# Four-stage graph network: convolution, relation, sage and attention layers over edges

A Trainium2 kernel in raw Bass, and a series of changes to it. Each change is traced through the code, then its result is given.

Edges are placed by destination tile into records, and `phase_visits` turns the record chunks into 416 visits, each pairing a chunk of 128 edges with one of 25 node tiles. In `phase_edges` indirect DMAs gather source rows into `c.gat`, the vector engine builds one-hot matrices in `c.sel`, the tensor engine multiplies the two into `c.psum[j]`, and the vector engine adds each product into the tile of `c.acc` that the visit names. Groups of eight visits alternate between two rings of buffers inside hardware loops. Each `Count` pairs a semaphore with a Python number `n`, and a phase forms its wait thresholds from the value of `n` that it reads at its start, such as `add0`. The layers run one after another through blocks for linear maps, normalisation, relation tables and attention scores.

## The inputs

The reference program's inputs, by name, type and shape:

~~~text
x: float32 [3125, 256]
src: int32 [50000]
dst: int32 [50000]
edge_type_200: int32 [50000]
edge_type_8: int32 [50000]
L0_gnn_W1: float32 [256, 256]
L0_gnn_b1: float32 [256]
L0_gnn_W2: float32 [256, 256]
L0_gnn_b2: float32 [256]
L0_gnn_W3: float32 [256, 256]
L0_gnn_b3: float32 [256]
L1_gnn_weight: float32 [8, 256, 256]
L1_gnn_gamma: float32 [256]
L1_gnn_beta: float32 [256]
L2_gnn_W0_self: float32 [256, 256]
L2_gnn_W0_neigh: float32 [256, 256]
L2_gnn_b0: float32 [256]
L2_gnn_W1_self: float32 [256, 256]
L2_gnn_W1_neigh: float32 [256, 256]
L2_gnn_b1: float32 [256]
L2_gnn_W2_self: float32 [256, 256]
L2_gnn_W2_neigh: float32 [256, 256]
L2_gnn_b2: float32 [256]
L3_gnn_rel_emb: float32 [200, 256]
L3_gnn_weight_neighbor: float32 [256, 256]
L3_gnn_a: float32 [768, 1]
L3_gnn_W3: float32 [768, 768]
L3_gnn_loop_weight: float32 [256, 256]
L3_gnn_evolve_loop_weight: float32 [256, 256]
~~~

## The kernel

This version passes the check below. Parts that the changes do not touch are left out, as marked.

~~~python
import concourse.bass as bass
from concourse import mybir
from contextlib import ExitStack
F32 = mybir.dt.float32
BF16 = mybir.dt.bfloat16
I32 = mybir.dt.int32
ALU = mybir.AluOpType
ACT = mybir.ActivationFunctionType
AX = mybir.AxisListType
P = 128
N = 3125
D = 256
E = 50000
NT = -(-N // P)
LAST = N - (NT - 1) * P
NC = -(-E // P)
EP = NC * P
NREL = 8
R = 200
EPS = 1e-5
PAD_DST = 8000
NI = NC + NT
NIP = 512
GRP = 8
NG = NI // GRP
UN = 5
assert NG % 4 == 0 and NT % UN == 0
class Count:
    def __init__(self, ctx, nc, name):
        self.sem = ctx.enter_context(nc.semaphore(name))
# ... lines 31 to 34 left out
    def inc(self, ins, times=1):
        ins.then_inc(self.count.sem, 1)
        self.count.n += times
    def wait(self):
        self.eng.wait_ge(self.count.sem, self.count.n)
    def step(self, ins):
        self.inc(ins)
        self.wait()
class Core:
    pass
def allocate(nc, ctx, c):
    def sb(name, shape, dt=F32):
        return ctx.enter_context(nc.sbuf_tensor(name, shape, dt))
# ... lines 48 to 73 left out
    c.psum = [ctx.enter_context(nc.psum_tensor(f"bank{k}", [P, 512], F32)) for k in range(8)]
# ... lines 75 to 105 left out
    c.rec = nc.dram_tensor("edge_records", [EP, 4], I32, kind="Internal").ap()
    c.rtab = nc.dram_tensor("relation_table", [NT * P * NREL, D], F32, kind="Internal").ap()
    c.ltab = nc.dram_tensor("scored_table", [NT * P, D + 4], F32, kind="Internal").ap()
    c.tab = nc.dram_tensor("row_table", [NT * P, D], F32, kind="Internal").ap()
def phase_constants_and_planes(nc, c, p):
# ... lines 111 to 113 left out
    with nc.Block() as block:
# ... lines 115 to 128 left out
        def _(sp):
            sp.wait_ge(c.s_pool.sem, pool0 + 4)
            for k, (name, plane) in enumerate(planes):
                src = c.ins[name]
                sp.dma_start(plane[0:whole, :], src[0:whole * NC].rearrange("(p j) -> p j", j=NC)
                             ).then_inc(c.s_load.sem, 16)
                sp.dma_start(plane[whole:whole + 1, 0:E - whole * NC],
                             src[whole * NC:E].rearrange("(o j) -> o j", o=1)).then_inc(c.s_load.sem, 16)
            sp.dma_start(c.x[:, 0:NT - 1, :], c.ins["x"][0:(NT - 1) * P, :].rearrange("(t p) d -> p t d", p=P)
                         ).then_inc(c.s_load.sem, 16)
            sp.dma_start(c.x[0:LAST, NT - 1, :], c.ins["x"][(NT - 1) * P:N, :]).then_inc(c.s_load.sem, 16)
# ... lines 140 to 159 left out
        def _(pe):
            pe.wait_ge(c.s_dve.sem, c.s_dve.n)
            nc.tensor.matmul(c.psum[0][:, 0:NT + 1], p.lower[:, :], p.cnt[:, :], start=True, stop=True)
            nc.tensor.matmul(c.psum[1][:, 0:NT + 1], c.ones[:, :], p.cnt[:, :], start=True, stop=True
                             ).then_inc(c.s_pe.sem, 1)
# ... lines 165 to 167 left out
    with nc.Block() as block:
        pe1 = c.s_pe.n
        @block.vector
        def _(dve):
# ... lines 172 to 184 left out
            ch.inc(v.tensor_copy(p.place_i[:, :], p.place[:, :]))
            for k, plane in enumerate((p.src, p.dst, p.et8, p.et200)):
                ch.inc(v.tensor_copy(p.rec_sb[:, :, k], plane[:, :]))
            ch.step(v.tensor_tensor(p.off[:, :], p.place[:, :], p.edge_no[:, :], ALU.not_equal))
            ch.step(v.tensor_reduce(p.moved[:, 0:1], p.off[:, :], AX.X, ALU.add))
        @block.tensor
        def _(pe):
            pe.wait_ge(c.s_dve.sem, c.s_dve.n)
            nc.tensor.matmul(c.psum[2][:, 0:1], c.ones[:, :], p.moved[:, 0:1], start=True, stop=True
                             ).then_inc(c.s_pe.sem, 1)
    c.s_pe.n += 1
    with nc.Block() as block:
        dve1, pool1 = c.s_dve.n, c.s_pool.n
        @block.vector
        def _(dve):
            ch = Chain(dve, c.s_dve)
            ch.step(nc.vector.tensor_scalar(p.flag[:, 0:1], c.psum[2][:, 0:1], 1.0, None, ALU.min))
        @block.gpsimd
        def _(pool):
# ... lines 204 to 211 left out
            with pool.Else():
                with pool.Fori(0, NC) as j:
                    nc.gpsimd.tensor_copy(p.one_place[:, 0:1], p.place_i[:, bass.ds(j, 1)])
                    nc.gpsimd.tensor_copy(p.one_rec[:, :], p.rec_sb[:, bass.ds(j, 1), :]
                                          .rearrange("p o k -> p (o k)")).then_inc(c.s_rec.sem, 1)
                    pool.wait_ge(c.s_rec.sem, j + 1)
                    nc.gpsimd.tensor_tensor(p.spare[:, 0:1], p.place_i[:, 0:1], p.place_i[:, 0:1], ALU.add)
                    nc.gpsimd.indirect_dma_start(c.rec, bass.IndirectOffsetOnAxis(p.one_place[:, 0:1], 0),
                                                 p.one_rec[:, :], None).then_inc(c.s_scat.sem, 16)
                    pool.wait_ge(c.s_scat.sem, j * 16 + 16)
def phase_visits(nc, c, p):
    NQ = NIP // P
    NLO = 17
# ... lines 225 to 227 left out
    with nc.Block() as block:
        @block.gpsimd
        def _(pool):
            ch = Chain(pool, c.s_pool)
            ch.inc(nc.gpsimd.memset(p.last_dst[:, :], 0))
            ch.inc(nc.gpsimd.iota(p.visit_no[:, :], [[1, NIP]], base=0, channel_multiplier=0,
                                  allow_small_or_imprecise_dtypes=True))
            ch.inc(nc.gpsimd.iota(p.chunk_no[:, :], [[P, NQ]], base=0, channel_multiplier=1,
                                  allow_small_or_imprecise_dtypes=True))
        @block.sync
        def _(sp):
            sp.wait_ge(c.s_pool.sem, pool0 + 1)
            ends = c.rec.rearrange("(j e) k -> j (e k)", e=P)
            with nc.allow_non_contiguous_dma(reason="one word per chunk"):
                for q in range(NQ):
                    rows = P if q < NQ - 1 else tail
                    sp.dma_start(p.last_dst[0:rows, q:q + 1], ends[q * P:q * P + rows, 4 * (P - 1) + 1:4 * (P - 1) + 2]
                                 ).then_inc(c.s_load.sem, 16)
        @block.vector
        def _(dve):
            ch = Chain(dve, c.s_dve)
            v = nc.vector
            ch.step(v.tensor_single_scalar(p.hi_i[:, :], p.dst[:, :], P - 1, ALU.bitwise_and))
            ch.step(v.tensor_copy(p.lo[:, :], p.hi_i[:, :]))
            def onehots(g, slot):
                return v.tensor_tensor(p.lo_hot[:, slot, :, :],
# ... lines 254 to 301 left out
        def _(pe):
            pe.wait_ge(c.s_dve.sem, c.s_dve.n)
            for q in range(NQ):
                ins = nc.tensor.matmul(c.psum[0][:, :], c.ones[:, :], p.gone[:, q, :],
                                       start=q == 0, stop=q == NQ - 1)
            ins.then_inc(c.s_pe.sem, 1)
# ... lines 308 to 310 left out
        def _(dve):
            ch = Chain(dve, c.s_dve)
            v = nc.vector
            ch.step(v.tensor_scalar(p.chunk_row[:, :], c.psum[0][:, :], float(NC - 1), None, ALU.min))
            ch.step(v.tensor_tensor(p.tile_f[:, :], p.visit_no[:, :], p.chunk_row[:, :], ALU.subtract))
            ch.step(v.tensor_scalar(c.tile_row[:, :], p.tile_f[:, :], float(NT - 1), None, ALU.min))
        @block.tensor
        def _(pe):
            pe.wait_ge(c.s_dve.sem, c.s_dve.n)
            for q in range(NQ):
                ins = nc.tensor.transpose(c.psum[1][:, q * P:(q + 1) * P], p.chunk_row[:, q * P:(q + 1) * P],
                                          c.ident[:, :])
            ins.then_inc(c.s_pe.sem, 1)
# ... lines 324 to 327 left out
        def _(dve):
            ch = Chain(dve, c.s_dve)
            ch.step(nc.vector.tensor_copy(p.chunk_of[:, :], c.psum[1][:, 0:NQ * P:P]))
            dve.wait_ge(c.s_fetch.sem, 16 * NQ)
            for k in range(4):
                ch.inc(nc.vector.tensor_copy(p.fetched_f[:, :, k, :],
                                             p.fetched[:, :, :].rearrange("p q (e k) -> p q e k", k=4)[:, :, :, k]))
        @block.gpsimd
        def _(pool):
            pool.wait_ge(c.s_dve.sem, dve1 + 1)
            rows = c.rec.rearrange("(j e) k -> j (e k)", e=P)
            for q in range(NQ):
                nc.gpsimd.indirect_dma_start(p.fetched[:, q, :], None, rows,
                                             bass.IndirectOffsetOnAxis(p.chunk_of[:, q:q + 1], 0)
                                             ).then_inc(c.s_fetch.sem, 16)
        @block.tensor
        def _(pe):
            pe.wait_ge(c.s_dve.sem, c.s_dve.n)
            for k in range(4):
                for q in range(NQ):
                    ins = nc.tensor.transpose(c.psum[2 + k][:, q * P:(q + 1) * P], p.fetched_f[:, q, k, :],
                                              c.ident[:, :])
            ins.then_inc(c.s_pe.sem, 1)
    c.s_pe.n += 1
    with nc.Block() as block:
        @block.vector
        def _(dve):
            ch = Chain(dve, c.s_dve)
            v = nc.vector
            src, dst, et8, et200 = c.psum[2], c.psum[3], c.psum[4], c.psum[5]
            ch.inc(v.tensor_copy(c.col_src[:, :], src[:, :]))
            ch.inc(v.tensor_copy(c.col_et[:, :], et200[:, :]))
            ch.inc(v.tensor_copy(p.src_f[:, :], src[:, :]))
            ch.inc(v.tensor_copy(p.dst_f[:, :], dst[:, :]))
            ch.step(v.tensor_scalar(p.first_f[:, :], p.tile_f[:, :], float(P), None, ALU.mult))
            ch.inc(v.tensor_tensor(c.col_dst[:, :], p.dst_f[:, :], p.first_f[:, :], ALU.subtract))
            ch.step(v.tensor_scalar(p.src_f[:, :], p.src_f[:, :], float(NREL), None, ALU.mult))
            ch.step(v.tensor_tensor(p.src_f[:, :], p.src_f[:, :], et8[:, :], ALU.add))
            ch.step(v.tensor_copy(c.col_src8[:, :], p.src_f[:, :]))
def phase_rsqrt(nc, c, out, inp, n):
    dve0, act0 = c.s_dve.n, c.s_scaled.n
    root, sq = c.root[:, 0:n], c.root[:, n:2 * n]
    with nc.Block() as block:
        @block.scalar
        def _(act):
            nc.scalar.activation(root, inp[:, :], ACT.Sqrt).then_inc(c.s_scaled.sem, 1)
        @block.vector
        def _(dve):
            ch = Chain(dve, c.s_dve)
            v = nc.vector
            dve.wait_ge(c.s_scaled.sem, act0 + 1)
            ch.step(v.reciprocal(out[:, :], root))
            for _ in range(2):
                ch.step(v.tensor_tensor(sq, out[:, :], out[:, :], ALU.mult))
                ch.step(v.tensor_tensor(sq, sq, inp[:, :], ALU.mult))
                ch.step(v.tensor_scalar(sq, sq, -0.5, 1.5, ALU.mult, ALU.add))
                ch.step(v.tensor_tensor(out[:, :], out[:, :], sq, ALU.mult))
    c.s_scaled.n += 1
def prepare(nc, c):
    with ExitStack() as ctx:
        p = Core()
        def sb(name, shape, dt=F32):
            return ctx.enter_context(nc.sbuf_tensor(name, shape, dt))
        p.src, p.dst, p.et8, p.et200, p.hi_i, p.place_i = (
            sb("p_" + name, [P, NC], I32) for name in ("src", "dst", "et8", "et200", "hi_i", "place_i"))
        p.hi = sb("p_hi", [P, NC])
        p.lo = p.hi
        p.edge_no = sb("p_edge_no", [P, NC])
        p.part_no = sb("p_part_no", [P, 1])
        p.zero = sb("p_zero", [P, 1])
        p.lower = sb("p_lower", [P, P])
        p.inb = c.h[:, :, :].rearrange("p t d -> p (t d)")[:, 0:(NT + 1) * NC // 2].bitcast(BF16).rearrange(
            "p (t j) -> p t j", j=NC)
        p.run = c.acc[:, :, :].rearrange("p t d -> p (t d)")[:, 0:(NT + 1) * NC].rearrange(
            "p (t j) -> p t j", j=NC)
        p.before = sb("p_before", [P, NT + 2])
        p.cnt = sb("p_cnt", [P, NT + 1])
        p.base = sb("p_base", [P, NT + 2])
        p.corr = sb("p_corr", [P, NT + 1])
        p.place = sb("p_place", [P, NC])
        p.off = sb("p_off", [P, NC])
        p.rec_sb = c.xt2[:, :, :].rearrange("p s d -> p (s d)")[:, 0:4 * NC].bitcast(I32).rearrange("p (j k) -> p j k", k=4)
        p.moved = sb("p_moved", [P, 1])
        p.flag = sb("p_flag", [P, 1], I32)
        p.one_place = sb("p_one_place", [P, 1], I32)
        p.spare = sb("p_spare", [P, 1], I32)
        p.one_rec = sb("p_one_rec", [P, 4], I32)
        c.s_copied = Count(ctx, nc, "records_copied")
        c.s_rec = Count(ctx, nc, "record_staged")
        c.s_scat = Count(ctx, nc, "record_scattered")
        phase_constants_and_planes(nc, c, p)
        p.last_dst = sb("p_last_dst", [P, 4], I32)
        p.last_hi = sb("p_last_hi", [P, 4], I32)
        p.visit_no = sb("p_visit_no", [P, NIP])
        p.chunk_no = sb("p_chunk_no", [P, 4])
        p.past = sb("p_past", [P, 4])
        p.leave = sb("p_leave", [P, 4])
        hf = c.acc[:, :, :].rearrange("p t d -> p (t d)")
        p.lo_hot = hf[:, 0:2 * 17 * P // 2].bitcast(BF16).rearrange("p (s k n) -> p s k n", s=2, k=17)
        p.gone = hf[:, 0:4 * NIP].rearrange("p (q n) -> p q n", q=4)
        p.fetched = hf[:, 2048:4096].bitcast(I32).rearrange("p (q n) -> p q n", q=4)
        p.fetched_f = hf[:, 4096:6144].rearrange("p (q k e) -> p q k e", q=4, k=4)
        p.deg_loop = sb("p_deg_loop", [P, NT])
        p.chunk_row = c.xs[:, 0:2, :].rearrange("p s d -> p (s d)")
        p.tile_f = c.xs[:, 2:4, :].rearrange("p s d -> p (s d)")
        p.chunk_of = sb("p_chunk_of", [P, 4], I32)
        p.src_f = hf[:, 0:NIP]
        p.dst_f = hf[:, NIP:2 * NIP]
# ... lines 436 to 439 left out
def phase_edges(nc, c, table, index):
    st0, sel0, mm0, add0 = c.s_stage.n, c.s_sel.n, c.s_mm.n, c.s_add.n
    gat0 = [s.n for s in c.s_gat]
    with nc.Block() as block:
# ... lines 444 to 469 left out
        def _(dve):
# ... lines 471 to 475 left out
            def group(g, ring):
                tiles = [dve.value_load(c.tile_row[0:1, bass.ds(g * GRP + j, 1)], min_val=0, max_val=NT - 1)
                         for j in range(GRP)]
                for j in range(GRP):
                    onehot(g * GRP + (GRP + j), (1 - ring) * GRP + j)
                    dve.wait_ge(c.s_mm.sem, g * GRP + (mm0 + j + 1))
                    dve.wait_ge(c.s_add.sem, g * GRP + (add0 + j))
                    into = c.acc[:, bass.ds(tiles[j], 1), 0:D].rearrange("p o d -> p (o d)")
                    nc.vector.tensor_tensor(into, into, c.psum[j][:, 0:D], ALU.add).then_inc(c.s_add.sem, 1)
            with dve.Fori(0, NG // 2) as it:
                for ring in range(2):
                    group(it * 2 + ring, ring)
        @block.tensor
        def _(pe):
            def group(g, ring, turn, first):
                pe.wait_ge(c.s_sel.sem, g * GRP + (sel0 + GRP))
                for j in range(GRP):
                    k = ring * GRP + j
                    pe.wait_ge(c.s_gat[k].sem, turn * 16 + (gat0[k] + 16))
                    if not first:
                        pe.wait_ge(c.s_add.sem, g * GRP + (add0 + j + 1 - GRP))
                    nc.tensor.matmul(c.psum[j][:, 0:D], c.sel[:, k, :], c.gat[:, k, 0:D], start=True, stop=True
                                     ).then_inc(c.s_mm.sem, 1)
# ... lines 499 to 505 left out
    c.s_mm.n += NI
    c.s_add.n += NI
    for s in c.s_gat:
        s.n += 16 * NG // 2
def phase_load(nc, c, loads):
    with nc.Block() as block:
        @block.sync
        def _(sp):
            for dst, src in loads:
                sp.dma_start(dst, src).then_inc(c.s_load.sem, 16)
            sp.wait_ge(c.s_load.sem, c.s_load.n + 16 * len(loads))
    c.s_load.n += 16 * len(loads)
# ... lines 518 to 527 left out
def phase_gcn_linear(nc, c, source, layer):
# ... lines 529 to 533 left out
    with nc.Block() as block:
# ... lines 535 to 549 left out
        def _(act):
            src = source if first else c.h
            def scale(t, s, early):
                if not first:
                    act.wait_ge(c.s_dve.sem, t + (dve0 + 1))
                if not early:
                    act.wait_ge(c.s_tr.sem, t + (tr0 + 1 - UN))
                nc.scalar.activation(c.xs[:, s, :], tile_of(src, t), ACT.Copy, scale=col_of(c.dinv, t)
                                     ).then_inc(c.s_scaled.sem, 1)
            def evict(t, s, early):
# ... lines 560 to 593 left out
        def _(sp):
            for g in range(NT // UN):
                sp.wait_ge(c.s_out.sem, out0 + UN * (g + 1))
                sp.dma_start(c.tab[g * UN * P:(g + 1) * UN * P, :].rearrange("(t p) d -> p t d", p=P),
                             c.accd[:, g * UN:(g + 1) * UN, :]).then_inc(c.s_store.sem, 16)
            sp.wait_ge(c.s_store.sem, st0 + 16 * (NT // UN))
# ... lines 600 to 627 left out
            ch.step(v.tensor_scalar(c.var[:, :], c.mv[:, :, 1], EPS, None, ALU.add))
    phase_rsqrt(nc, c, c.rstd, c.var, NT)
    with nc.Block() as block:
        @block.vector
        def _(dve):
            v = nc.vector
            ch = Chain(dve, c.s_dve)
            sweep = sweeps(dve, c, ch)
            sweep(lambda t, s: v.tensor_scalar(tile_of(c.x, t), tile_of(c.x, t),
                                               c.mv[:, bass.ds(t, 1), 0:1].rearrange("p o k -> p (o k)"),
                                               col_of(c.rstd, t), ALU.subtract, ALU.mult))
def phase_store(nc, c, out):
    with nc.Block() as block:
        @block.sync
        def _(sp):
            whole = NT - 1
            sp.dma_start(out[0:whole * P, :].rearrange("(t p) d -> p t d", p=P), c.x[:, 0:whole, :]
                         ).then_inc(c.s_store.sem, 16)
            sp.dma_start(out[whole * P:N, :], c.x[0:LAST, whole, :]).then_inc(c.s_store.sem, 16)
            sp.wait_ge(c.s_store.sem, c.s_store.n + 32)
    c.s_store.n += 32
def phase_start(nc, c):
    with nc.Block() as block:
        @block.vector
        def _(dve):
            ch = Chain(dve, c.s_dve)
            ch.step(nc.vector.memset(c.x[:, NT - 1, :], 0.0))
            nc.vector.memset(c.valid[:, :], 0.0).then_inc(c.s_add.sem, 1)
        @block.gpsimd
        def _(pool):
            ch = Chain(pool, c.s_pool)
            ch.inc(nc.gpsimd.iota(c.node_no[:, :], [[0, P]], base=0, channel_multiplier=1,
                                  allow_small_or_imprecise_dtypes=True))
            ch.step(nc.gpsimd.iota(c.lane_r[:, :], [[1, R]], base=0, channel_multiplier=0,
                                   allow_small_or_imprecise_dtypes=True))
    c.s_add.n += 1
def phase_zero(nc, c, width):
    with nc.Block() as block:
        @block.vector
        def _(dve):
            ch = Chain(dve, c.s_dve)
            ch.step(nc.vector.memset(c.acc[:, :, 0:width], 0.0))
def phase_relation_table(nc, c):
    QB = NREL * D // 512
    sc0, tr0, xt0, lin0, out0, st0 = (s.n for s in (c.s_scaled, c.s_tr, c.s_xt, c.s_lin, c.s_out, c.s_store))
    slot0 = [s.n for s in c.s_slot]
    banks_t = [c.psum[s // 2][:, (s % 2) * D:(s % 2 + 1) * D] for s in range(UN)]
    rows = c.acc[:, :, :].rearrange("p t d -> p (t d)")[:, 0:UN * NREL * D].rearrange("p (s n) -> p s n", s=UN)
    dram = c.rtab.rearrange("(n r) d -> n (r d)", r=NREL)
    with nc.Block() as block:
        @block.scalar
        def _(act):
            def body(t, s, early):
                if not early:
                    act.wait_ge(c.s_tr.sem, t + (tr0 + 1 - UN))
                nc.scalar.copy(c.xs[:, s, :], tile_of(c.x, t)).then_inc(c.s_scaled.sem, 1)
                act.wait_ge(c.s_tr.sem, t + (tr0 + 1))
                if not early:
                    act.wait_ge(c.s_lin.sem, t * QB + (lin0 + QB * (1 - UN)))
                nc.scalar.copy(c.xt[:, s, :], banks_t[s]).then_inc(c.s_xt.sem, 1)
                if not early:
                    act.wait_ge(c.s_slot[s].sem, turn_of(t) * 16 + slot0[s])
                for q in range(0, QB, 2):
# ... lines 691 to 694 left out
        def _(dve):
            def body(t, s, early):
                if not early:
                    dve.wait_ge(c.s_slot[s].sem, turn_of(t) * 16 + slot0[s])
                for q in range(1, QB, 2):
                    dve.wait_ge(c.s_lin.sem, t * QB + (lin0 + q + 1))
                    nc.vector.tensor_copy(rows[:, s, q * 512:(q + 1) * 512], c.psum[3 + q][:, :]
                                          ).then_inc(c.s_odd.sem, 1)
            unrolled(dve, body)
# ... lines 704 to 724 left out
        def _(sp):
            def body(t, s, early):
                sp.wait_ge(c.s_out.sem, t * (QB // 2) + (out0 + QB // 2))
                sp.wait_ge(c.s_odd.sem, t * (QB // 2) + (c.s_odd.n + QB // 2))
                sp.dma_start(dram[t * P:(t + 1) * P, :], rows[:, s, :]).then_inc(c.s_slot[s].sem, 16)
            for t in range(NT):
                body(t, t % UN, False)
            for s in range(UN):
                sp.wait_ge(c.s_slot[s].sem, slot0[s] + 16 * (NT // UN))
# ... lines 734 to 742 left out
def turn_of(t):
    return Turn.now
# ... lines 745 to 752 left out
def phase_batch_norm(nc, c):
# ... lines 754 to 757 left out
            def _(pe):
                nc.tensor.matmul(c.psum[0][:, 0:D], c.ones[:, :], data[:, 0, :], start=True, stop=False)
                for t in range(1, NT):
                    ins = nc.tensor.matmul(c.psum[0][:, 0:D], tail if t == NT - 1 else c.ones[:, :],
                                           data[:, t, :], start=False, stop=t == NT - 1)
                ins.then_inc(c.s_pe.sem, 1)
        c.s_pe.n += 1
    sums(c.accd, c.ones[:, :])
    with nc.Block() as block:
        @block.vector
        def _(dve):
            v = nc.vector
            ch = Chain(dve, c.s_dve)
            sweep = sweeps(dve, c, ch)
            ch.inc(v.tensor_scalar(c.valid[:, :], c.node_no[:, :], float(LAST), None, ALU.is_lt))
            ch.step(v.tensor_scalar(c.mean[:, :], c.psum[0][:, 0:D], 1.0 / N, None, ALU.mult))
            sweep(lambda t, s: v.tensor_tensor(tile_of(c.accd, t), tile_of(c.accd, t), c.mean[:, :], ALU.subtract))
            sweep(lambda t, s: v.tensor_tensor(tile_of(c.h, t), tile_of(c.accd, t), tile_of(c.accd, t), ALU.mult))
    sums(c.h, c.valid[:, :])
    with nc.Block() as block:
        @block.vector
        def _(dve):
            ch = Chain(dve, c.s_dve)
            ch.step(nc.vector.tensor_scalar(c.mean[:, :], c.psum[0][:, 0:D], 1.0 / N, EPS, ALU.mult, ALU.add))
# ... lines 782 to 784 left out
        def _(dve):
            v = nc.vector
            ch = Chain(dve, c.s_dve)
            sweep = sweeps(dve, c, ch)
            ch.step(v.tensor_tensor(c.gain[:, :], c.gain[:, :], c.bias[:, 0, :], ALU.mult))
            sweep(lambda t, s: v.tensor_tensor(tile_of(c.h, t), tile_of(c.accd, t), c.gain[:, :], ALU.mult))
            sweep(lambda t, s: v.tensor_tensor(tile_of(c.h, t), tile_of(c.h, t), c.bias[:, 1, :], ALU.add))
def phase_to_table(nc, c, source, table, width):
    st0 = c.s_store.n
    with nc.Block() as block:
        @block.sync
        def _(sp):
            sp.dma_start(table.rearrange("(t p) d -> p t d", p=P), source).then_inc(c.s_store.sem, 16)
            sp.wait_ge(c.s_store.sem, st0 + 16)
        @block.vector
        def _(dve):
            ch = Chain(dve, c.s_dve)
            if width > D:
                dve.wait_ge(c.s_store.sem, st0 + 16)
            ch.step(nc.vector.memset(c.acc[:, :, 0:width], 0.0))
    c.s_store.n += 16
def phase_sage_linear(nc, c, source, layer):
# ... lines 807 to 809 left out
    with nc.Block() as block:
# ... lines 811 to 824 left out
        def _(act):
            def body(t, s, early):
                if not early:
                    act.wait_ge(c.s_tr.sem, t + (tr0 + 1 - UN))
                nc.scalar.copy(c.xs[:, s, :], tile_of(source, t)).then_inc(c.s_scaled.sem, 1)
                act.wait_ge(c.s_tr.sem, t + (tr0 + 1))
                if not early:
                    act.wait_ge(c.s_lin.sem, t + (lin0 + 1 - UN))
                nc.scalar.copy(c.xt2[:, s, :], c.psum[bank_of[s]][:, :]).then_inc(c.s_xt.sem, 1)
            unrolled(act, body)
        @block.tensor
        def _(pe):
            def body(t, s, early):
# ... lines 838 to 842 left out
                for k in range(4):
                    src = (c.xs if k < 2 else c.tmp)[:, s, (k % 2) * P:(k % 2 + 1) * P]
                    ins = nc.tensor.transpose(bank[:, k * P:(k + 1) * P], src, c.ident[:, :])
                ins.then_inc(c.s_tr.sem, 1)
                pe.wait_ge(c.s_xt.sem, t + (xt0 + 1))
# ... lines 848 to 857 left out
def phase_attention_weights(nc, c, m):
    pe0, dve0, act0 = c.s_pe.n, c.s_dve.n, c.s_scaled.n
    w3 = c.acc[:, :, :].rearrange("p t d -> p (t d)")[:, 0:6 * 3 * D].rearrange("p (q n) -> p q n", q=6)
    a_row = c.h[:, 0:3, :].rearrange("p t d -> p (t d)")
    rest = R - P
# ... lines 863 to 871 left out
        def _(dve):
            v = nc.vector
            ch = Chain(dve, c.s_dve)
            for q in range(6):
                ch.inc(v.tensor_tensor_reduce(out=c.h[:, 4:7, :].rearrange("p t d -> p (t d)"), in0=w3[:, q, :],
                                              in1=a_row, scale=1.0, scalar=0.0, op0=ALU.mult, op1=ALU.add,
                                              accum_out=m.wv[:, q:q + 1]))
                ch.wait()
            for q in range(4):
                ch.inc(v.tensor_copy(m.wide[:, q, :], m.wv[:, 2 + q:3 + q].to_broadcast([P, P])))
        @block.tensor
        def _(pe):
            for k in range(2):
                nc.tensor.transpose(c.psum[0][:, k * D:k * D + P], m.rel[:, 0, k * P:(k + 1) * P], c.ident[:, :])
                ins = nc.tensor.transpose(c.psum[0][:, k * D + P:k * D + R], m.rel[0:rest, 1, k * P:(k + 1) * P],
                                          c.ident[0:rest, 0:rest])
            ins.then_inc(c.s_pe.sem, 1)
        @block.scalar
        def _(act):
            act.wait_ge(c.s_pe.sem, pe0 + 1)
            for k in range(2):
                ins = nc.scalar.copy(m.rel_t[:, k, :], c.psum[0][:, k * D:k * D + R])
            ins.then_inc(c.s_scaled.sem, 1)
    c.s_pe.n += 1
    c.s_scaled.n += 1
    with nc.Block() as block:
        @block.tensor
        def _(pe):
            for k in range(2):
                nc.tensor.matmul(c.psum[1][:, 0:R], m.wide[:, 2 + k, :], m.rel_t[:, k, :], start=k == 0, stop=k == 1)
            for k in range(2):
                nc.tensor.matmul(c.psum[2][:, 0:D], m.rel_t[:, k, 0:P], c.w[:, k, 0:D], start=k == 0, stop=k == 1)
            for k in range(2):
                ins = nc.tensor.matmul(c.psum[3][0:rest, 0:D], m.rel_t[:, k, P:R], c.w[:, k, 0:D],
                                       start=k == 0, stop=k == 1)
            ins.then_inc(c.s_pe.sem, 1)
        @block.vector
        def _(dve):
            v = nc.vector
            ch = Chain(dve, c.s_dve)
            dve.wait_ge(c.s_pe.sem, c.s_pe.n + 1)
            ch.inc(v.tensor_copy(m.rel_score[:, :], c.psum[1][:, 0:R]))
            ch.inc(v.tensor_copy(m.rel_w[:, 0, :], c.psum[2][:, 0:D]))
            ch.inc(v.tensor_copy(m.rel_w[0:rest, 1, :], c.psum[3][0:rest, 0:D]))
            ch.inc(v.tensor_scalar(m.neg_et[:, :], c.col_et[:, :], -1.0, None, ALU.mult))
            ch.inc(v.tensor_copy(c.accd, c.x[:, :, :]))
            ch.inc(v.memset(c.acc[:, :, D:D + 4], 0.0))
    c.s_pe.n += 1
def phase_node_scores(nc, c, m):
    sc0, tr0, xt0, lin0, out0 = (s.n for s in (c.s_scaled, c.s_tr, c.s_xt, c.s_lin, c.s_out))
    banks_t = [c.psum[s // 2][:, (s % 2) * D:(s % 2 + 1) * D] for s in range(UN)]
    with nc.Block() as block:
        @block.scalar
        def _(act):
            def body(t, s, early):
                if not early:
                    act.wait_ge(c.s_tr.sem, t + (tr0 + 1 - UN))
                nc.scalar.copy(c.xs[:, s, :], tile_of(c.x, t)).then_inc(c.s_scaled.sem, 1)
                act.wait_ge(c.s_tr.sem, t + (tr0 + 1))
                if not early:
                    act.wait_ge(c.s_lin.sem, t + (lin0 + 1 - UN))
                nc.scalar.copy(c.xt[:, s, :], banks_t[s]).then_inc(c.s_xt.sem, 1)
            unrolled(act, body)
        @block.tensor
        def _(pe):
            def body(t, s, early):
                pe.wait_ge(c.s_scaled.sem, t + (sc0 + 1))
                if not early:
                    pe.wait_ge(c.s_xt.sem, t + (xt0 + 1 - UN))
                for k in range(2):
                    ins = nc.tensor.transpose(banks_t[s][:, k * P:(k + 1) * P], c.xs[:, s, k * P:(k + 1) * P],
                                              c.ident[:, :])
                ins.then_inc(c.s_tr.sem, 1)
                pe.wait_ge(c.s_xt.sem, t + (xt0 + 1))
                if not early:
                    pe.wait_ge(c.s_out.sem, t + (out0 + 1 - UN))
                for k in range(2):
                    nc.tensor.matmul(c.psum[3 + s][:, P:P + 1], c.xt[:, s, k * P:(k + 1) * P], m.wv[:, k:k + 1],
                                     start=k == 0, stop=k == 1)
                for k in range(2):
                    ins = nc.tensor.matmul(c.psum[3 + s][:, 0:P], m.wide[:, k, :], c.xt[:, s, k * P:(k + 1) * P],
                                           start=k == 0, stop=k == 1)
                ins.then_inc(c.s_lin.sem, 1)
            unrolled(pe, body)
        @block.vector
        def _(dve):
            def body(t, s, early):
                dve.wait_ge(c.s_lin.sem, t + (lin0 + 1))
                nc.vector.tensor_copy(m.dst_score[:, bass.ds(t * P, P)], c.psum[3 + s][:, 0:P])
                nc.vector.tensor_copy(c.acc[:, bass.ds(t, 1), D:D + 1].rearrange("p o d -> p (o d)"),
                                      c.psum[3 + s][:, P:P + 1]).then_inc(c.s_out.sem, 1)
            unrolled(dve, body)
    for s in (c.s_scaled, c.s_tr, c.s_xt, c.s_lin, c.s_out):
        s.n += NT
def phase_attention_edges(nc, c, m):
    st0, sel0, mm0, add0, al0, sco0, rel0 = (s.n for s in (c.s_stage, c.s_sel, c.s_mm, c.s_add, c.s_alpha,
                                                         c.s_score, c.s_rel))
    gat0 = [s.n for s in c.s_gat]
    dve0 = c.s_dve.n
    with nc.Block() as block:
        @block.gpsimd
        def _(pool):
            def copy_indices(group, slot):
                nc.gpsimd.tensor_copy(c.stage[:, slot * GRP:(slot + 1) * GRP],
                                      c.col_src[:, bass.ds(group * GRP, GRP)]).then_inc(c.s_stage.sem, 1)
            def gather(slot, ring):
                for j in range(GRP):
                    nc.gpsimd.indirect_dma_start(
                        c.gat[:, ring * GRP + j, :], None, c.ltab,
                        bass.IndirectOffsetOnAxis(c.stage[:, slot * GRP + j:slot * GRP + j + 1], 0)
                    ).then_inc(c.s_gat[ring * GRP + j].sem, 16)
            copy_indices(0, 0)
            copy_indices(1, 1)
            for g in range(4):
                if g >= 2:
                    pool.wait_ge(c.s_mm.sem, mm0 + GRP * (g - 1))
                pool.wait_ge(c.s_stage.sem, st0 + g + 1)
                copy_indices(g + 2, (g + 2) % 4)
                gather(g % 4, g % 2)
            with pool.Fori(1, NG // 4) as it:
                for s in range(4):
                    pool.wait_ge(c.s_mm.sem, it * (4 * GRP) + (mm0 + GRP * (s - 1)))
                    pool.wait_ge(c.s_stage.sem, it * 4 + (st0 + s + 1))
                    copy_indices(it * 4 + (s + 2), (s + 2) % 4)
                    gather(s, s % 2)
        @block.scalar
        def _(act):
            def group(g, ring, first):
# ... lines 1000 to 1011 left out
                act.wait_ge(c.s_score.sem, g + (sco0 + 1))
                nc.scalar.activation(m.expo[:, ring, :], m.score[:, ring, :], ACT.Exp).then_inc(c.s_alpha.sem, 1)
            for ring in range(2):
                group(ring, ring, True)
# ... lines 1016 to 1019 left out
        def _(dve):
            v = nc.vector
            def group(g, ring, turn):
# ... lines 1023 to 1025 left out
                for j in range(GRP):
                    v.scalar_tensor_tensor(m.junk[:, 0:P], c.lane[:, :], c.col_dst[:, bass.ds(g * GRP + j, 1)],
                                           m.dst_score[:, bass.ds(tiles[j] * P, P)], ALU.is_equal, ALU.mult,
                                           accum_out=m.by_dst[:, ring, j:j + 1]).then_inc(c.s_dve.sem, 1)
                    dve.wait_ge(c.s_dve.sem, g * (2 * GRP + 5) + (dve0 + 2 * j + 1))
                    v.scalar_tensor_tensor(m.junk[:, 0:R], m.lane_r[:, :], c.col_et[:, bass.ds(g * GRP + j, 1)],
                                           m.rel_score[:, :], ALU.is_equal, ALU.mult,
                                           accum_out=m.by_rel[:, ring, j:j + 1]).then_inc(c.s_dve.sem, 1)
                    dve.wait_ge(c.s_dve.sem, g * (2 * GRP + 5) + (dve0 + 2 * j + 2))
                for j in range(GRP):
                    dve.wait_ge(c.s_gat[ring * GRP + j].sem, turn * 16 + (gat0[ring * GRP + j] + 16))
                v.tensor_tensor(m.score[:, ring, :], m.by_dst[:, ring, :], m.by_rel[:, ring, :], ALU.add
                                ).then_inc(c.s_dve.sem, 1)
                dve.wait_ge(c.s_dve.sem, g * (2 * GRP + 5) + (dve0 + 2 * GRP + 1))
                v.tensor_tensor(m.score[:, ring, :], m.score[:, ring, :], c.gat[:, ring * GRP:(ring + 1) * GRP, D],
                                ALU.add).then_inc(c.s_dve.sem, 1)
                dve.wait_ge(c.s_dve.sem, g * (2 * GRP + 5) + (dve0 + 2 * GRP + 2))
                v.tensor_scalar(m.leak[:, ring, :], m.score[:, ring, :], 0.01, None, ALU.mult).then_inc(c.s_dve.sem, 1)
                dve.wait_ge(c.s_dve.sem, g * (2 * GRP + 5) + (dve0 + 2 * GRP + 3))
                v.tensor_tensor(m.score[:, ring, :], m.score[:, ring, :], m.leak[:, ring, :], ALU.max
                                ).then_inc(c.s_score.sem, 1)
                dve.wait_ge(c.s_alpha.sem, g + (al0 + 1))
                v.reciprocal(m.alpha[:, ring, :], m.expo[:, ring, :]).then_inc(c.s_dve.sem, 1)
                dve.wait_ge(c.s_dve.sem, g * (2 * GRP + 5) + (dve0 + 2 * GRP + 4))
                v.tensor_tensor(m.alpha[:, ring, :], m.alpha[:, ring, :], m.expo[:, ring, :], ALU.mult
                                ).then_inc(c.s_dve.sem, 1)
                dve.wait_ge(c.s_dve.sem, g * (2 * GRP + 5) + (dve0 + 2 * GRP + 5))
                for j in range(GRP):
                    v.tensor_scalar(c.sel[:, ring * GRP + j, :], c.lane[:, :], c.col_dst[:, bass.ds(g * GRP + j, 1)],
                                    m.alpha[:, ring, j:j + 1], ALU.is_equal, ALU.mult).then_inc(c.s_sel.sem, 1)
                for j in range(GRP):
                    dve.wait_ge(c.s_mm.sem, g * GRP + (mm0 + j + 1))
                    if not (isinstance(g, int) and g == 0 and j == 0):
                        dve.wait_ge(c.s_add.sem, g * GRP + (add0 + j))
                    into = c.acc[:, bass.ds(tiles[j], 1), :].rearrange("p o d -> p (o d)")
                    v.tensor_tensor(into, into, c.psum[j][:, 0:D + R], ALU.add).then_inc(c.s_add.sem, 1)
            with dve.Fori(0, NG // 2) as it:
                for ring in range(2):
                    group(it * 2 + ring, ring, it)
        @block.tensor
        def _(pe):
            def group(g, ring, turn, first):
                pe.wait_ge(c.s_sel.sem, g * GRP + (sel0 + GRP))
                for j in range(GRP):
                    k = ring * GRP + j
                    pe.wait_ge(c.s_gat[k].sem, turn * 16 + (gat0[k] + 16))
                    if not first:
                        pe.wait_ge(c.s_add.sem, g * GRP + (add0 + j + 1 - GRP))
                    nc.tensor.matmul(c.psum[j][:, 0:D], c.sel[:, k, :], c.gat[:, k, 0:D], start=True, stop=True)
                    pe.wait_ge(c.s_rel.sem, g * (2 * GRP) + (rel0 + 2 * j + 2))
# ... lines 1076 to 1084 left out
    c.s_mm.n += NI
    c.s_add.n += NI
    c.s_alpha.n += NG
    c.s_score.n += NG
# ... lines 1089 to 1092 left out
def phase_attention_linear(nc, c, m):
# ... lines 1094 to 1096 left out
    with nc.Block() as block:
# ... lines 1098 to 1117 left out
        def _(act):
            for t in range(NT):
                b = banks[t % 2]
                if t >= 2:
                    act.wait_ge(c.s_lin.sem, lin0 + t - 1)
                act.wait_ge(c.s_tr.sem, tr0 + t + 1)
                nc.scalar.copy(m.xt3[:, t % 2, 0:2 * D], b[0][:, :])
                nc.scalar.copy(m.xt3[:, t % 2, 2 * D:3 * D], b[1][:, 0:D]).then_inc(c.s_xt.sem, 1)
        @block.tensor
        def _(pe):
            for t in range(NT):
# ... lines 1129 to 1131 left out
                for k in range(2):
                    nc.tensor.transpose(b[0][:, k * P:(k + 1) * P], c.acc[:, t, k * P:(k + 1) * P], c.ident[:, :])
                nc.tensor.transpose(b[0][:, D:D + P], c.acc[:, t, D:D + P], c.ident[:, :])
                nc.tensor.transpose(b[0][0:rest, D + P:2 * D], c.acc[:, t, D + P:D + R], c.ident[:, :])
                for k in range(2):
                    ins = nc.tensor.transpose(b[1][:, k * P:(k + 1) * P], c.x[:, t, k * P:(k + 1) * P], c.ident[:, :])
# ... lines 1138 to 1174 left out
    for k in range(3):
        source = c.x if k == 0 else c.h
        loads = [(c.w[:, :, 0:D], halves(ins[f"L2_gnn_W{k}_self"])), (c.w[:, :, D:2 * D], halves(ins[f"L2_gnn_W{k}_neigh"]))]
        if k == 0:
            loads += [(c.bias[:, j, :], row_of(ins[f"L2_gnn_b{j}"])) for j in range(3)]
        phase_load(nc, c, loads)
        phase_to_table(nc, c, source[:, :, :], c.tab, D)
        phase_edges(nc, c, c.tab, c.col_src)
        phase_sage_linear(nc, c, source, k)
    phase_norm(nc, c, None, None)
def layer_attention(nc, c):
    with ExitStack() as ctx:
        m = Core()
        def sb(name, shape, dt=F32):
            return ctx.enter_context(nc.sbuf_tensor(name, shape, dt))
        m.rel = sb("m_rel", [P, 2, D])
        m.rel_t = sb("m_rel_t", [P, 2, R])
        m.rel_w = sb("m_rel_w", [P, 2, D])
        m.wv = sb("m_wv", [P, 6])
        m.wide = sb("m_wide", [P, 4, P])
        m.rel_score = sb("m_rel_score", [P, R])
        flat = c.h[:, :, :].rearrange("p t d -> p (t d)")
        m.dst_score = flat[:, 0:NT * P]
        m.neg_et = sb("m_neg_et", [P, NIP])
        m.lane_r = c.lane_r
        m.rel_hot = flat[:, NT * P:NT * P + 2 * GRP * R].rearrange("p (s r) -> p s r", r=R)
        m.junk = sb("m_junk", [P, R])
        m.by_dst, m.by_rel, m.score, m.leak, m.expo, m.alpha = (
            sb("m_" + name, [P, 2, GRP]) for name in ("by_dst", "by_rel", "score", "leak", "expo", "alpha"))
        m.no_in = sb("m_no_in", [P, NT])
        m.xt3 = c.w[:, :, 4 * D:7 * D]
        phase_attention_weights(nc, c, m)
        phase_node_scores(nc, c, m)
        phase_to_table(nc, c, c.acc[:, :, 0:D + 4], c.ltab, D + R)
        phase_attention_edges(nc, c, m)
        phase_attention_linear(nc, c, m)
        phase_norm(nc, c, None, None)
def row_of(v):
    return v.rearrange("(o d) -> o d", o=1).to_broadcast([P, D])
def build(nc, ins, out, stage=3):
    c = Core()
    c.ins = ins
    with ExitStack() as ctx:
        allocate(nc, ctx, c)
        phase_start(nc, c)
        prepare(nc, c)
        layer_convolutions(nc, c)
        if stage >= 1:
            layer_relations(nc, c)
        if stage >= 2:
            layer_sage(nc, c)
        if stage >= 3:
            layer_attention(nc, c)
        phase_store(nc, c, out)
NAMES = {"x": "x", "src": "src", "dst": "dst", "et200": "edge_type_200", "et8": "edge_type_8"}
def kernel(**inputs):
# ... lines 1231 to 1237 left out
    for name in inputs:
        a = _np.ascontiguousarray(inputs[name])
        arrays[f"in_{name}"] = a
        args[short.get(name, name)] = nc.dram_tensor(f"in_{name}", a.shape, _mybir.dt.from_np(a.dtype),
                                                     kind="ExternalInput").ap()
    out = nc.dram_tensor("out_0", (N, D), _mybir.dt.float32, kind="ExternalOutput").ap()
# ... lines 1244 to 1247 left out
~~~

## The check

Each version is built for the chip and then run in the instruction-level simulator with its race detector on. The run must end, and the outputs must be finite and agree with the reference within bounds. A version can fail by a data race (a PSUM bank conflict among them), a semaphore race, a deadlock, NaN or inf, wrong values, a read of memory that it has not written, or a refusal by the build. The simulator fills memory that was never written with NaN and refuses most reads of bytes that still belong to an earlier tile.

## Change 1, to the kernel above

~~~diff
--- before.py
+++ after.py
@@ -388,8 +388,8 @@
         p = Core()
         def sb(name, shape, dt=F32):
             return ctx.enter_context(nc.sbuf_tensor(name, shape, dt))
-        p.src, p.dst, p.et8, p.et200, p.hi_i, p.place_i = (
-            sb("p_" + name, [P, NC], I32) for name in ("src", "dst", "et8", "et200", "hi_i", "place_i"))
+        for name in ("src", "dst", "et8", "et200", "hi_i", "place_i"):
+            p.__dict__[name] = (sb("p_" + name, [P, NC], I32))
         p.hi = sb("p_hi", [P, NC])
         p.lo = p.hi
         p.edge_no = sb("p_edge_no", [P, NC])
@@ -652,7 +652,6 @@
         def _(dve):
             ch = Chain(dve, c.s_dve)
             ch.step(nc.vector.memset(c.x[:, NT - 1, :], 0.0))
-            nc.vector.memset(c.valid[:, :], 0.0).then_inc(c.s_add.sem, 1)
         @block.gpsimd
         def _(pool):
             ch = Chain(pool, c.s_pool)
@@ -660,7 +659,6 @@
                                   allow_small_or_imprecise_dtypes=True))
             ch.step(nc.gpsimd.iota(c.lane_r[:, :], [[1, R]], base=0, channel_multiplier=0,
                                    allow_small_or_imprecise_dtypes=True))
-    c.s_add.n += 1
 def phase_zero(nc, c, width):
     with nc.Block() as block:
         @block.vector
@@ -968,6 +966,7 @@
                                                          c.s_score, c.s_rel))
     gat0 = [s.n for s in c.s_gat]
     dve0 = c.s_dve.n
+    CH = 6
     with nc.Block() as block:
         @block.gpsimd
         def _(pool):
@@ -1199,8 +1198,8 @@
         m.lane_r = c.lane_r
         m.rel_hot = flat[:, NT * P:NT * P + 2 * GRP * R].rearrange("p (s r) -> p s r", r=R)
         m.junk = sb("m_junk", [P, R])
-        m.by_dst, m.by_rel, m.score, m.leak, m.expo, m.alpha = (
-            sb("m_" + name, [P, 2, GRP]) for name in ("by_dst", "by_rel", "score", "leak", "expo", "alpha"))
+        for name in ("by_dst", "by_rel", "score", "leak", "expo", "alpha"):
+            m.__dict__[name] = sb("m_" + name, [P, 2, GRP])
         m.no_in = sb("m_no_in", [P, NT])
         m.xt3 = c.w[:, :, 4 * D:7 * D]
         phase_attention_weights(nc, c, m)
~~~

The change allocates six of the `p_` buffers and six of the `m_` buffers in loops that set `__dict__`, removes the `c.valid` memset in `phase_start` with its `c.s_add` increment and count, and defines `CH`. Two things are to be checked: whether `c.s_add.n` equals the increments made on `c.s_add.sem` whenever a phase takes it as `add0`, and whether every read of `c.valid` follows a full write of it.

`add0` is read from `c.s_add.n`. The diff takes one increment, the `.then_inc(c.s_add.sem, 1)` on the memset, and one count, `c.s_add.n += 1`, out of `phase_start`, so both sides fall by one. In `phase_edges` the vector loop makes `NG // 2` = 26 trips of two rings of eight adds, 416 increments, and `c.s_add.n += NI` adds 391 + 25 = 416. `phase_attention_edges` has the same loop bounds and the same count. Number and semaphore agree at each `add0`, and the first wait, for `add0 + 0`, is met on arrival.

`sums(c.accd, c.ones[:, :])` takes `c.ones` for its last tile. Before `sums(c.h, c.valid[:, :])` a vector block writes all of `c.valid[:, :]` with the `ALU.is_lt` op, and the `ch.step` on `c.mean` waits for a count that includes that write. The removed zeros were overwritten there.

The two loops make the same six allocations in the same order under the same names, and `CH = 6` emits no instruction.

Verdict: it passes the check.

Result: the version passed the check.

## Change 2, to the kernel above

~~~diff
--- before.py
+++ after.py
@@ -652,7 +652,6 @@
         def _(dve):
             ch = Chain(dve, c.s_dve)
             ch.step(nc.vector.memset(c.x[:, NT - 1, :], 0.0))
-            nc.vector.memset(c.valid[:, :], 0.0).then_inc(c.s_add.sem, 1)
         @block.gpsimd
         def _(pool):
             ch = Chain(pool, c.s_pool)
@@ -660,7 +659,6 @@
                                   allow_small_or_imprecise_dtypes=True))
             ch.step(nc.gpsimd.iota(c.lane_r[:, :], [[1, R]], base=0, channel_multiplier=0,
                                    allow_small_or_imprecise_dtypes=True))
-    c.s_add.n += 1
 def phase_zero(nc, c, width):
     with nc.Block() as block:
         @block.vector
~~~

The change removes from `phase_start` the memset of `c.valid`, the increment of `c.s_add.sem` attached to it, and the line `c.s_add.n += 1`. Two things are to be checked: whether `phase_batch_norm` writes all of `c.valid` before `sums(c.h, c.valid[:, :])` reads it, and whether `c.s_add.n` equals the increments made on `c.s_add.sem` when `phase_edges` takes `add0`.

`c.valid` is the last-tile operand of `sums(c.h, c.valid[:, :])`. Ahead of that call, `phase_batch_norm` issues `v.tensor_scalar(c.valid[:, :], c.node_no[:, :], float(LAST), None, ALU.is_lt)`, which writes every element: one on partitions below 53, zero on the others. Its source `c.node_no` still comes from the `iota` in `phase_start`. `ch.inc` counts the write, and the `ch.step` on `c.mean` waits for a number that includes it, so the write has finished before the sweeps and before the next `sums` block. The earlier `sums(c.accd, c.ones[:, :])` is given `c.ones` in that position.

For `c.s_add`, the memset carried one increment and the removed line carried one count, so their difference is unchanged. `phase_edges` then makes 26 · 2 · 8 = 416 increments and adds `NI` = 416 to `n`. Each `add0` therefore equals the semaphore, the wait for `add0 + 0` opens at once, and the wait for `add0 + j` opens when `j` adds have completed.

Verdict: it passes the check.

Result: the version passed the check.

## Change 3, on top of change 1

~~~diff
--- before.py
+++ after.py
@@ -913,7 +913,6 @@
             ch.inc(v.tensor_copy(m.rel_w[0:rest, 1, :], c.psum[3][0:rest, 0:D]))
             ch.inc(v.tensor_scalar(m.neg_et[:, :], c.col_et[:, :], -1.0, None, ALU.mult))
             ch.inc(v.tensor_copy(c.accd, c.x[:, :, :]))
-            ch.inc(v.memset(c.acc[:, :, D:D + 4], 0.0))
     c.s_pe.n += 1
 def phase_node_scores(nc, c, m):
     sc0, tr0, xt0, lin0, out0 = (s.n for s in (c.s_scaled, c.s_tr, c.s_xt, c.s_lin, c.s_out))
@@ -966,7 +965,6 @@
                                                          c.s_score, c.s_rel))
     gat0 = [s.n for s in c.s_gat]
     dve0 = c.s_dve.n
-    CH = 6
     with nc.Block() as block:
         @block.gpsimd
         def _(pool):
~~~

The change removes the memset of `c.acc[:, :, D:D + 4]` from `phase_attention_weights` and the line `CH = 6` from `phase_attention_edges`. Two things are to be checked: whether every element of `c.acc[:, :, 0:D + 4]` has been written when `phase_to_table` copies it to `c.ltab`, and whether no column of `c.gat` past `D` reaches a result in `phase_attention_edges`.

`phase_to_table` receives `c.acc[:, :, 0:D + 4]` and copies columns 0 to 259 of every tile to `c.ltab`. `phase_node_scores` writes column 256 through `D:D + 1`. Columns 257 to 259 belonged to the removed memset. The memset inside `phase_to_table`, of width `D + R` = 456, waits for `st0 + 16` first, so it follows the copy.

Earlier contents do not fill the gap. A row of `c.acc` is 456 words, the width of `c.psum[j][:, 0:D + R]` added into it. The longest flat views printed, `p.run` and `rows`, end at 26 · 391 = 10166 and 5 · 8 · 256 = 10240 words, while column 257 of tile 22 is word 22 · 456 + 257 = 10289. In tiles 22 to 24 the copy reads words of `c.acc` that were never written.

The printed readers of `c.gat` take `0:D` for the matmul and column `D` for the score, so the pad columns reach neither result. What is broken is the rule against reading unwritten memory, which the copy itself violates.

Verdict: it reads memory that it has not written, or goes out of bounds.

Result: the version read memory that it had not written, or went out of bounds.

~~~text
RuntimeError: Attempt to read data for sbuf tensor acc (id: 8) accessed memory that's partially uninitialized
~~~
